# A change to a kernel

A Trainium2 kernel in raw Bass. Each change is traced through the code before it is run; then its result is given, and at the end why.

## The inputs

From the reference program:

~~~python
kernel_name = 'mk_macaron_d1_jaxref_r8_1c9702'
_drawn_inputs = setup_inputs
def setup_inputs(seed: int=0):
    np.random.seed(seed)
    _w = jnp.asarray
    def _L0_attn_setup():
        import jax, jax.numpy as jnp
        import numpy as np
        DIM_Q = 128
        DIM_K = 128
        DIM_V = 128
        OUT_DIM = 128
        B, N = (4, 256)
        def _layer_norm(h, gamma, beta, eps=1e-05):
            mu = jnp.mean(h, axis=-1, keepdims=True)
            var = jnp.mean(jnp.square(h - mu), axis=-1, keepdims=True)
            return (h - mu) * jax.lax.rsqrt(var + eps) * gamma + beta
        key = jax.random.key(seed)
        ks = jax.random.split(key, 8)
        s_in = 1.0 / np.sqrt(DIM_Q)
        s_v = 1.0 / np.sqrt(DIM_V)
        return {'x': jax.random.normal(ks[0], (B, N, DIM_Q), dtype=jnp.float32), 'Wq': jax.random.normal(ks[1], (DIM_Q, DIM_K), dtype=jnp.float32) * s_in, 'Wk': jax.random.normal(ks[2], (DIM_Q, DIM_K), dtype=jnp.float32) * s_in, 'Wv': jax.random.normal(ks[3], (DIM_Q, DIM_V), dtype=jnp.float32) * s_in, 'Wfc': jax.random.normal(ks[4], (DIM_V, OUT_DIM), dtype=jnp.float32) * s_v, 'bfc': jax.random.normal(ks[5], (OUT_DIM,), dtype=jnp.float32) * 0.02, 'gamma': jnp.ones((DIM_V,), dtype=jnp.float32), 'beta': jnp.zeros((DIM_V,), dtype=jnp.float32)}
    _L0_attn_in = _L0_attn_setup()
    def _L0_ffn_setup():
        import jax, jax.numpy as jnp
        import numpy as np
        TOP_K = 2
        EPS = 1e-09
        key = jax.random.key(seed)
        ks = jax.random.split(key, 6)
        B, T, D, H, E = (4, 256, 128, 256, 8)
        x = jax.random.normal(ks[0], (B, T, D), dtype=jnp.float32)
        Wg = jax.random.normal(ks[1], (E, D), dtype=jnp.float32) * 0.02
        W1 = jax.random.normal(ks[2], (E, 2 * H, D), dtype=jnp.float32) * 0.02
        b1 = jax.random.normal(ks[3], (E, 2 * H), dtype=jnp.float32) * 0.02
        Wo = jax.random.normal(ks[4], (D, H), dtype=jnp.float32) * 0.02
        bo = jax.random.normal(ks[5], (D,), dtype=jnp.float32) * 0.02
        return {'x': x, 'Wg': Wg, 'W1': W1, 'b1': b1, 'Wo': Wo, 'bo': bo}
    _L0_ffn_in = _L0_ffn_setup()
    _d = {'L0_attn_x': _L0_attn_in['x'], 'L0_attn_Wq': _L0_attn_in['Wq'], 'L0_attn_Wk': _L0_attn_in['Wk'], 'L0_attn_Wv': _L0_attn_in['Wv'], 'L0_attn_Wfc': _L0_attn_in['Wfc'], 'L0_attn_bfc': _L0_attn_in['bfc'], 'L0_attn_gamma': _L0_attn_in['gamma'], 'L0_attn_beta': _L0_attn_in['beta'], 'L0_ffn_Wg': _L0_ffn_in['Wg'], 'L0_ffn_W1': _L0_ffn_in['W1'], 'L0_ffn_b1': _L0_ffn_in['b1'], 'L0_ffn_Wo': _L0_ffn_in['Wo'], 'L0_ffn_bo': _L0_ffn_in['bo']}
    _x0 = _d['L0_attn_x']
    _d['L0_attn_x'] = jax.random.normal(jax.random.fold_in(jax.random.key(seed), 1), (4, 1024, 128), dtype=_x0.dtype)
    del _x0
    return _d
def setup_inputs(seed=0):
    import zlib
    import numpy as np
    out = dict(_drawn_inputs(seed))
    spreads = {'L0_attn_gamma': (1.0, 0.2), 'L0_attn_beta': (0.0, 0.1)}
    factors = {'L0_attn_bfc': 3.532,
     'L0_ffn_Wg': 3.706,
     'L0_ffn_W1': 3.194,
     'L0_ffn_b1': 8.0,
     'L0_ffn_Wo': 3.161}
    for name, (base, spread) in spreads.items():
        noise = np.random.default_rng([zlib.crc32(name.encode()), seed]).standard_normal(out[name].shape)
        drawn = base * np.exp(spread * noise) if base else spread * noise
        out[name] = jnp.asarray(drawn.astype(out[name].dtype))
    for name, factor in factors.items():
        out[name] = (out[name] * factor).astype(out[name].dtype)
    return out
~~~

## The kernel

This version passes the check below. Parts that the changes do not touch are left out, as marked.

~~~python
from contextlib import ExitStack
import concourse.bass as bass
from concourse import mybir
F32 = mybir.dt.float32
F32R = mybir.dt.float32r
U32 = mybir.dt.uint32
ALU = mybir.AluOpType
ACT = mybir.ActivationFunctionType
AX = mybir.AxisListType
P = 128
LN_EPS = 1e-05
TOPK_EPS = 1e-09
MASKED = -1e30
RING = 4
CREDIT = 1
class Chain:
    def __init__(self, eng, sem):
        self.eng, self.sem, self.base, self.n = eng, sem, 0, 0
    def step(self, ins):
        ins.then_inc(self.sem, 1)
        self.n += 1
    def wait(self):
        self.eng.wait_ge(self.sem, self.base + self.n)
def wait_for(eng, sem, count):
    if not (isinstance(count, int) and count <= 0):
        eng.wait_ge(sem, count)
def pT_count(n):
    return sum(t // 4 + 1 for t in range(max(n, 0)))
def pv_before(g):
    n = 0
    while pT_count(n + 1) <= g:
        n += 1
    return n + 1
SIDE = {(4, 0): ("xT", 0), (5, 0): ("q", 0), (5, 1): ("k", 0), (6, 0): ("xT", 1), (6, 1): ("yT", 0),
        (7, 0): ("v", 0), (7, 1): ("fc", 0), (8, 0): ("q", 1), (8, 1): ("k", 1), (9, 1): ("v", 1),
        (10, 1): ("yT", 1), (11, 1): ("fc", 1)}
PROJECTIONS = [("q", 0), ("k", 0), ("v", 0), ("q", 1), ("k", 1), ("v", 1)]
FIRST_UNITS = [("xT", 0), ("xT", 1)] + PROJECTIONS
OWN = ("yT", "fc")
AHEAD = 4
def macaron_kernel(nc, x_in, wq, wk, wv, wfc, bfc, gamma, beta, wg, w1, b1, wo, bo, out):
    B, N, D = x_in.shape
    E, H2, _ = w1.shape
    H = H2 // 2
    HC = H // P
    TILES = B * N // P
    MT = 4
    MACROS = TILES // MT
    BT = N // P
    SCALE = 1.0 / float(D) ** 0.5
    assert D == P and H2 == 512 and E == 8 and BT == 2 * MT
    x_tiles = x_in.rearrange("b (t p) d -> p (b t) d", p=P)
    out_tiles = out.rearrange("b (t p) d -> p (b t) d", p=P)
    with ExitStack() as ctx:
        def sb(name, shape, dt=F32):
            return ctx.enter_context(nc.sbuf_tensor(name, shape, dt))
        def ps(name, shape):
            return ctx.enter_context(nc.psum_tensor(name, shape, F32))
        def sem(name):
            return ctx.enter_context(nc.semaphore(name))
        x = sb("x", [P, TILES, D])
        ident = sb("ident", [P, P])
        ident_r = sb("ident_r", [P, P], F32R)
        causal_f = sb("causal_f", [P, P])
        causal_r = sb("causal_r", [P, P], F32R)
        expert_no = sb("expert_no", [P, MT, E])
        minus_half = sb("minus_half", [P, TILES])
        ln_eps = sb("ln_eps", [P, TILES])
        bo_rows = sb("bo_rows", [P, D])
        bfc_rows = sb("bfc_rows", [P, D])
        gamma_col = sb("gamma_col", [P, 1])
        beta_col = sb("beta_col", [P, 1])
        last_col = sb("last_col", [P, E * MT])
        w1_rows = sb("w1_rows", [P, E * MT, D])
        b1_rows = sb("b1_rows", [E * MT, P])
        wg_rows = sb("wg_rows", [E, D])
        wo_rows = sb("wo_rows", [D, H])
        sq_raw = sb("sq_raw", [P, 4, D])
        w1_h = sb("w1_h", [P, E, H2], F32R)
# ... lines 80 to 143 left out
        yn = sb("yn", [P, MT, D])
        yT = sb("yT", [P, MT * P])
        yT_h = sb("yT_h", [P, MT * P], F32R)
        yT_l = sb("yT_l", [P, MT * P], F32R)
        x_bfc = sb("x_bfc", [P, MT, D])
        ps_h = ps("ps_h", [P, RING, 512])
        ps_t = ps("ps_t", [P, 512])
# ... lines 151 to 156 left out
        names = """x_first x_rest w1_in0 w1_in1 w1_in2 w1_in3 b1_in small_in sq_in rows_in const_id const_ones
# ... lines 158 to 160 left out
            x_stat a_stat a_rstd a_xn a_xT a_xh a_xl pj_done pj_hi pj_lo vf_done sc_done max_done exp_done
            pT_done ph_done pl_done pv_done yrow_done y_stat y_rs yn_done yT_done yt_done yh_done yl_done
            fc_done xb_done xa_done out_done dve_chain pool_chain""".split()
        S = {n: sem(n) for n in names}
        block = ctx.enter_context(nc.Block())
        @block.sync
        def _(sp):
            w1_blocks = w1.rearrange("e (j p) d -> p (e j) d", p=P)
            sp.dma_start(x[:, 0:MT, :], x_tiles[:, 0:MT, :]).then_inc(S["x_first"], 16)
            for c in range(4):
                cs = slice(c * 2 * MT, (c + 1) * 2 * MT)
                sp.dma_start(w1_rows[:, cs, :], w1_blocks[:, cs, :]).then_inc(S[f"w1_in{c}"], 16)
            sp.dma_start(x[:, MT:TILES, :], x_tiles[:, MT:TILES, :]).then_inc(S["x_rest"], 16)
            for m in range(MACROS):
                sp.wait_ge(S["x_done"], CREDIT + TILES + MT * (m + 1))
                sp.dma_start(out_tiles[:, m * MT:(m + 1) * MT, :], x[:, m * MT:(m + 1) * MT, :])\
                    .then_inc(S["out_done"], 16)
            sp.wait_ge(S["out_done"], 16 * MACROS)
        def pool_rstd(pool, chain, var, eps_out, result, done):
            n = var.shape[1]
            chain.step(pool.tensor_tensor(eps_out, var, ln_eps[:, 0:n], ALU.add))
            chain.wait()
            pool.tensor_tensor(result, eps_out, minus_half[:, 0:n], ALU.pow).then_inc(done, 1)
# ... lines 184 to 221 left out
        def at(n, b):
            return (b + 1, n - BT) if n >= BT else (b, n)
        def begun(b):
            return not (isinstance(b, int) and b < 0)
        def slot(b, size):
            return (b % 2) * size
        def side_unit(n, b, more, place):
            u = SIDE.get((n, place))
            if u and begun(b) and (more or u[0] in OWN):
                return u, (b if u[0] in OWN else b + 1)
            return None
        def part(t, lo, n):
            return t[:, lo:lo + n] if isinstance(lo, int) else t[:, bass.ds(lo, n)]
        @block.gpsimd
        def _(pool):
# ... lines 237 to 252 left out
            def prep(mg):
                pool.wait_ge(S["stat_done"], mg + 1)
                wait_for(pool, S["xn_done"], mg)
                pool_rstd(pool, chain, mean_var[:, :, 1], var_eps[:, :], rstd[:, :], S["rstd_done"])
            def residual(k, tg, tile):
                pool.wait_ge(S["bo_done"], tg + 1)
                wait_for(pool, S["x_done"], CREDIT + tg - 2)
                xt = x[:, tile:tile + 1, :] if isinstance(tile, int) else x[:, bass.ds(tile, 1), :]
                t = k % MT
                pool.tensor_tensor(resid[:, (k // MT) % 2, t:t + 1, :], xt, bo_comb[:, t:t + 1, :], ALU.add)\
                    .then_inc(S["resid_done"], 1)
# ... lines 264 to 270 left out
            def make_step(phase):
                def step(k, tg, mg, nxt):
                    residual(k, tg, tg - phase * TILES)
                    g = gated[:, k % 2]
                    for e in range(2, E, 2):
                        pool.wait_ge(S["gated_done"], E * tg + e + 2)
                        chain.step(pool.tensor_tensor(g[:, 0:2, :], g[:, 0:2, :], g[:, e:e + 2, :], ALU.add))
                        chain.wait()
                    wait_for(pool, S["gT_done"], CREDIT + tg - 1)
                    pool.tensor_tensor(g_sum[:, k % 2, :], g[:, 0, :], g[:, 1, :], ALU.add)\
                        .then_inc(S["gsum_done"], 1)
                    if k % MT == 0 and nxt is not None:
                        prep(mg + 1)
                return step
# ... lines 285 to 289 left out
            def half_norm(b, j):
                wait_for(pool, S["a_xT"], 2 * b + j - 1)
                tile = b * BT + j * MT
                mean, inv = ((t[:, tile:tile + MT] if isinstance(b, int) else t[:, bass.ds(tile, MT)])
                             for t in (b_mean_var[:, :, 0], b_rstd[:, :]))
                rows = x[:, tile:tile + MT, :] if isinstance(b, int) else x[:, bass.ds(tile, MT), :]
                chain.step(pool.tensor_tensor(xn_half[:, j, :, :], rows,
                                              mean[:, :, None].to_broadcast([P, MT, D]), ALU.subtract))
                chain.wait()
                pool.tensor_tensor(xn_half[:, j, :, :], xn_half[:, j, :, :],
                                   inv[:, :, None].to_broadcast([P, MT, D]), ALU.mult).then_inc(S["a_xn"], 1)
            def v_sum(b, j):
                pool.wait_ge(S["pj_lo"], CREDIT + 6 * b + 3 * j + 3)
                pool.wait_ge(S["xa_done"], CREDIT + (2 * b - 2 if not isinstance(b, int) else max(2 * b - 2, 0)))
                lo = slot(b, BT * D) + j * MT * D
                pool.tensor_tensor(part(v_f, lo, MT * D), part(v_h, lo, MT * D).bitcast(F32),
                                   part(v_l, lo, MT * D).bitcast(F32), ALU.add).then_inc(S["vf_done"], 1)
            def add_bfc(b, j):
                wait_for(pool, S["xa_done"], CREDIT + 2 * b + j)
                pool.tensor_tensor(x_bfc[:, :, :], x[:, bass.ds(b * BT + j * MT, MT), :],
                                   bfc_rows[:, None, :].to_broadcast([P, MT, D]), ALU.add)\
                    .then_inc(S["xb_done"], 1)
            def y_rstd_of(b, j):
                pool.wait_ge(S["y_stat"], 2 * b + j + 1)
                wait_for(pool, S["yn_done"], CREDIT + 2 * b + j)
                pool_rstd(pool, chain, y_mean_var[:, :, 1], y_var_eps[:, :], y_rstd[:, :], S["y_rs"])
            def step_a(n, b, more):
                if n == 4 and more:
                    half_norm(b + 1, 0)
                    half_norm(b + 1, 1)
                if n == 4:
                    y_rstd_of(b, 0)
                    add_bfc(b, 0)
                if n == 7 and more:
                    v_sum(b + 1, 0)
                if n == 8 and begun(b):
                    y_rstd_of(b, 1)
                    add_bfc(b, 1)
                if n == 10 and begun(b):
                    v_sum(b + 1, 1)
            half_norm(0, 0)
# ... lines 331 to 339 left out
        def _(act):
            for name in ("exp_done", "yh_done"):
                act.sem_inc(S[name], CREDIT)
            act.dma_start(wg_rows[:, :], wg).then_inc(S["small_in"], 16)
# ... lines 344 to 348 left out
            act.dma_start(bfc_rows[:, :], bfc.rearrange("(a d) -> a d", a=1).to_broadcast([P, D]))\
                .then_inc(S["rows_in"], 16)
            act.dma_start(gamma_col[:, :], gamma.rearrange("(p a) -> p a", a=1)).then_inc(S["rows_in"], 16)
            act.dma_start(beta_col[:, :], beta.rearrange("(p a) -> p a", a=1)).then_inc(S["rows_in"], 16)
            def xh(mg, parity):
                act.wait_ge(S["xT_done"], mg + 1)
                if not (isinstance(mg, int) and mg < 2):
                    act.wait_ge(S["h_done"], CREDIT + 4 * E * (mg - 1))
                act.activation(xT_h[:, parity, :], ps_t[:, :], ACT.Copy).then_inc(S["xh_done"], 1)
            def sigmoids(mg):
                act.wait_ge(S["below_done"], mg + 1)
                wait_for(act, S["comb_done"], mg)
                act.activation(sig_pos[:, :, :], below_max[:, :, :], ACT.Sigmoid)
                act.activation(sig_neg[:, :, :], below_max[:, :, :], ACT.Sigmoid, scale=-1.0)\
                    .then_inc(S["sig_done"], 1)
            def bo_part(k, tg, mg):
                if k % MT == 0:
                    act.wait_ge(S["comb_done"], mg + 1)
                wait_for(act, S["resid_done"], CREDIT + tg - 1)
                t = k % MT
                act.activation(bo_comb[:, t, :], bo_rows[:, :], ACT.Copy, scale=comb_sum[:, (k // MT) % 2, t:t + 1])\
                    .then_inc(S["bo_done"], 1)
            def gh(tg):
                act.wait_ge(S["gT_done"], CREDIT + tg + 1)
                wait_for(act, S["y_done"], CREDIT + tg)
                act.activation(gT_h[:, :], ps_g[:, 0:HC * P], ACT.Copy).then_inc(S["gh_done"], 1)
            def step(k, tg, mg, nxt):
                for e in range(E):
                    n = E * tg + e
                    act.wait_ge(S["h_done"], CREDIT + n + 1)
                    wait_for(act, S["gated_done"], n - RING + 1)
                    act.activation(gate[:, e % RING, :], ps_h[:, e % RING, H:2 * H], ACT.Sigmoid)\
                        .then_inc(S["gate_done"], 1)
                    if e == 1:
                        bo_part(k, tg, mg)
                    if e == 6 and k > 0:
                        gh(tg - 1)
                    if nxt is not None:
                        if k % MT == 2 and e == 4:
                            xh(mg + 1, (k // MT + 1) % 2)
                        if k % MT == 3 and e == 4:
                            sigmoids(mg + 1)
            xh(0, 0)
            for e in range(E):
                act.wait_ge(S["w_tp"], e + 1)
                act.activation(w1_h[:, e, :], ps_h[:, e % RING, :], ACT.Copy).then_inc(S["w_hi"], 1)
                if e == 0:
                    act.wait_ge(S["wg_tp"], 1)
                    act.activation(wg_h[:, :], ps_lg[:, 0:E], ACT.Copy).then_inc(S["wg_hi"], 1)
            act.wait_ge(S["wo_tp"], 1)
            act.activation(wo_h[:, :, :], ps_y[:, 0:HC * D].rearrange("p (c d) -> p c d", c=HC), ACT.Copy)\
                .then_inc(S["wo_hi"], 1)
            act.wait_ge(S["sq_in"], 64)
            act.activation(sq_h[:, :, :], sq_raw[:, :, :], ACT.Copy).then_inc(S["sq_hi"], 1)
            act.wait_ge(S["const_id"], 4)
            act.activation(ident_r[:, :], ident[:, :], ACT.Copy).then_inc(S["sq_hi"], 1)
            act.activation(causal_r[:, :], causal_f[:, :], ACT.Copy).then_inc(S["sq_hi"], 1)
            act.wait_ge(S["rows_in"], 64)
            sigmoids(0)
            ffn_steps(0, step, None, act.Fori)
            gh(TILES - 1)
            def side(u, b, bank=ps_t[:, :]):
                what, j = u
                if what == "xT":
                    act.wait_ge(S["a_xT"], 2 * b + j + 1)
                    wait_for(act, S["pj_done"], CREDIT + 6 * b)
                    act.activation(xT_h[:, j, :], bank, ACT.Copy).then_inc(S["a_xh"], 1)
                elif what == "yT":
                    act.wait_ge(S["yt_done"], CREDIT + 2 * b + j + 1)
                    wait_for(act, S["fc_done"], CREDIT + 2 * b + j)
                    act.activation(yT_h[:, :], yT[:, :], ACT.Copy).then_inc(S["yh_done"], 1)
                else:
                    u = PROJECTIONS.index((what, j))
                    act.wait_ge(S["pj_done"], CREDIT + 6 * b + u + 1)
                    if what == "q":
                        wait_for(act, S["sc_done"], BT * b - (4 if j == 0 else 0))
                        dst = q_h[:, j * 512:(j + 1) * 512]
                    else:
                        wait_for(act, S["pv_done"], CREDIT + BT * (b - 1))
                        if what == "v":
                            wait_for(act, S["vf_done"], CREDIT + 2 * (b - 1))
                        dst = part(k_h if what == "k" else v_h, slot(b, N) + j * 512, 512)
                    act.activation(dst, bank, ACT.Copy).then_inc(S["pj_hi"], 1)
            def exp_tile(b, i):
                act.wait_ge(S["max_done"], BT * b + i + 1)
                wait_for(act, S["pT_done"], CREDIT + 12 * b + (pT_count(i - 1) if i >= 2 else pT_count(i + 7) - 12))
                wait_for(act, S["yrow_done"], CREDIT + BT * b + (i - BT + 1 if i < AHEAD else 0))
                keys = (i + 1) * P
                s = ps_h[:, 2 * (i % 2):2 * (i % 2) + 2, :].rearrange("p a c -> p (a c)")[:, 0:keys]
                act.activation(probs[:, i % 2, 0:keys], s, ACT.Exp, bias=neg_max[:, i:i + 1], scale=SCALE,
                               accum_out=row_sum[:, i:i + 1]).then_inc(S["exp_done"], 1)
            def pT_high(b, i):
                for c in range(i // 4 + 1):
                    g = pT_count(i) + c
                    w = min(4, i + 1 - 4 * c) * P
                    act.wait_ge(S["pT_done"], CREDIT + 12 * b + g + 1)
                    wait_for(act, S["pv_done"], CREDIT + BT * b + (pv_before(g - 4) if g >= 4 else
                                                                  pv_before(g + 8) - BT))
                    act.activation(pT_h[:, g % 4, 0:w], ps_p[g % 2][:, 0:w], ACT.Copy).then_inc(S["ph_done"], 1)
            def step_a(n, b, more):
                if n + 1 < BT or more:
                    exp_tile(*at(n + 1, b))
                first, second = (side_unit(n, b, more, place) for place in (0, 1))
                if first:
                    side(*first)
                pT_high(*at(n, b))
                if second and second[0][0] != "fc":
                    side(*second)
            act.wait_ge(S["h_done"], CREDIT + E * TILES)
            for n, u in enumerate(FIRST_UNITS):
                side(u, 0, first_banks[n])
            exp_tile(0, 0)
            attention_steps(step_a, None, act.Fori)
            side(("yT", 1), B - 1)
            xh(MACROS, 0)
            sigmoids(MACROS)
            ffn_steps(1, step, None, act.Fori)
            gh(2 * TILES - 1)
        @block.tensor
        def _(pe):
            for name in ("gT_done", "h_done", "y_done", "pj_done", "pv_done", "pT_done", "fc_done", "yT_done"):
                pe.sem_inc(S[name], CREDIT)
            def product(dst, a_h, a_l, b_h, b_l, masked=None):
                pe.matmul(dst, a_h, b_h, start=True, stop=False)
                if masked is not None:
                    pe.matmul(masked, ident_r[:, :], causal_r[:, :], start=False, stop=False)
                pe.matmul(dst, a_h, b_l, start=False, stop=False)
                return pe.matmul(dst, a_l, b_h, start=False, stop=True)
            def transpose_rows(rows, done):
                for t in range(MT):
                    last = pe.transpose(ps_t[:, t * P:(t + 1) * P], rows(t), ident[:, :])
                last.then_inc(done, 1)
            def xT(mg):
                pe.wait_ge(S["xn_done"], mg + 1)
                wait_for(pe, S["xl_done"], mg)
                transpose_rows(lambda t: xn[:, t, :], S["xT_done"])
            def router(mg, parity):
                pe.wait_ge(S["xl_done"], mg + 1)
                wait_for(pe, S["lgc_done"], mg)
                for t in range(MT):
                    ts = slice(t * P, (t + 1) * P)
                    last = product(ps_lg[:, t * E:(t + 1) * E], xT_h[:, parity, ts], xT_l[:, parity, ts],
                                   wg_h[:, :], wg_l[:, :])
                last.then_inc(S["lg_done"], 1)
            def gT(k, tg):
                pe.wait_ge(S["gsum_done"], CREDIT + tg + 1)
                wait_for(pe, S["gl_done"], CREDIT + tg)
                for c in range(HC):
                    last = pe.transpose(ps_g[:, c * P:(c + 1) * P], g_sum[:, k % 2, c * P:(c + 1) * P], ident[:, :])
                last.then_inc(S["gT_done"], 1)
            def down(tg):
                pe.wait_ge(S["gl_done"], CREDIT + tg + 1)
                wait_for(pe, S["x_done"], CREDIT + tg)
                for c in range(HC):
                    cs = slice(c * P, (c + 1) * P)
                    pe.matmul(ps_y[:, 0:D], gT_h[:, cs], wo_h[:, c, :], start=c == 0, stop=False)
                    pe.matmul(ps_y[:, 0:D], gT_h[:, cs], wo_l[:, c, :], start=False, stop=False)
                    last = pe.matmul(ps_y[:, 0:D], gT_l[:, cs], wo_h[:, c, :], start=False, stop=c == HC - 1)
                last.then_inc(S["y_done"], 1)
            def step(k, tg, mg, nxt):
                for e in range(E):
                    n = E * tg + e
                    wait_for(pe, S["gated_done"], n - RING + 1)
                    if k == 0 and isinstance(tg, int) and tg == 0:
                        pe.wait_ge(S["w_lo"], min(e + RING + 1, E))
                    ts = slice((k % MT) * P, (k % MT + 1) * P)
                    product(ps_h[:, e % RING, :], xT_h[:, (k // MT) % 2, ts], xT_l[:, (k // MT) % 2, ts],
                            w1_h[:, e, :], w1_l[:, e, :]).then_inc(S["h_done"], 1)
                    if e == 2 and k > 1:
                        down(tg - 2)
                    if nxt is not None:
                        if k % MT == 2 and e == 2:
                            xT(mg + 1)
                        if k % MT == 3 and e == 1:
                            router(mg + 1, (k // MT + 1) % 2)
                    if e == 6 and k > 0:
                        gT(k - 1, tg - 1)
            def last_tiles(phase):
                end = (phase + 1) * TILES
                down(end - 2)
                gT(7, end - 1)
                down(end - 1)
            pe.wait_ge(S["const_id"], 4)
            pe.wait_ge(S["b1_in"], 16)
            pe.transpose(ps_g[:, 0:E * MT], b1_rows[:, :], ident[0:E * MT, 0:E * MT]).then_inc(S["b1_t"], 1)
            xT(0)
            pe.wait_ge(S["wprep"], 2)
            pe.transpose(ps_lg[:, 0:E], wg_rows[:, :], ident[0:E, 0:E]).then_inc(S["wg_tp"], 1)
            for e in range(E):
                pe.wait_ge(S["w1_sub_dve" if e // 2 % 2 else "w1_sub_pool"], e // 4 + 1)
                pe.wait_ge(S["b1_put"], e // 2 + 1)
                if e >= RING:
                    pe.wait_ge(S["w_lo"], e - RING + 1)
                for j in range(MT):
                    last = pe.transpose(ps_h[:, e % RING, j * P:(j + 1) * P], w1_rows[:, e * MT + j, :], ident[:, :])
                last.then_inc(S["w_tp"], 1)
                if e == 1:
                    pe.wait_ge(S["wg_lo"], 1)
                    router(0, 0)
            pe.wait_ge(S["small_in"], 32)
            for c in range(HC):
                last = pe.transpose(ps_y[:, c * D:(c + 1) * D], wo_rows[:, c * P:(c + 1) * P], ident[:, :])
            last.then_inc(S["wo_tp"], 1)
            ffn_steps(0, step, None, pe.Fori)
            last_tiles(0)
            def read_out(u, b):
                what, j = u
                if what == "xT":
                    wait_for(pe, S["a_xl"], 2 * b + j + 1)
                elif what == "yT":
                    pe.wait_ge(S["yt_done"], CREDIT + 2 * b + j + 1)
                elif what == "fc":
                    pe.wait_ge(S["xa_done"], CREDIT + 2 * b + j + 1)
                else:
                    pe.wait_ge(S["pj_lo"], CREDIT + 6 * b + PROJECTIONS.index(u) + 1)
            def bank_free(u, b, more):
                order = [v for v in SIDE.values() if more or v[0] in OWN]
                if u == order[0]:
                    read_out(PROJECTIONS[-1], b)
                    wait_for(pe, S["xa_done"], CREDIT + 2 * b)
                else:
                    before = order[order.index(u) - 1]
                    read_out(before, b if before[0] in OWN else b + 1)
            def side(u, b, bank=ps_t[:, :]):
                what, j = u
                if what in ("xT", "yT"):
                    if what == "xT":
                        pe.wait_ge(S["a_xn"], 2 * b + j + 1)
                        source = xn_half[:, j]
                    else:
                        pe.wait_ge(S["yn_done"], CREDIT + 2 * b + j + 1)
                        source = yn
                    for t in range(MT):
                        last = pe.transpose(bank[:, t * P:(t + 1) * P], source[:, t, :], ident[:, :])
                    last.then_inc(S["a_xT" if what == "xT" else "yT_done"], 1)
                    return
                if what == "fc":
                    pe.wait_ge(S["yl_done"], CREDIT + 2 * b + j + 1)
                    rows_h, rows_l, n, done = yT_h, yT_l, 3, S["fc_done"]
                else:
                    pe.wait_ge(S["a_xl"], 2 * b + j + 1)
                    rows_h, rows_l, n, done = xT_h[:, j, :], xT_l[:, j, :], "qkv".find(what), S["pj_done"]
                if what in ("v", "fc"):
                    for t in range(MT):
                        ts = slice(t * P, (t + 1) * P)
                        last = product(bank[:, ts], rows_h[:, ts], rows_l[:, ts], sq_h[:, n, :], sq_l[:, n, :])
                else:
                    last = product(bank[:, :], sq_h[:, n, :], sq_l[:, n, :], rows_h, rows_l)
                last.then_inc(done, 1)
            def scores(b, i):
                pe.wait_ge(S["pj_lo"], CREDIT + 6 * b + (2 if i < MT else 5))
                wait_for(pe, S["exp_done"], CREDIT + BT * b + i - 1)
                ns = slice(i * P, (i + 1) * P)
                for c in range(i // 4 + 1):
                    w = min(4, i + 1 - 4 * c) * P
                    lo = slot(b, N) + c * 512
                    bank = ps_h[:, 2 * (i % 2) + c, :]
                    last = product(bank[:, 0:w], q_h[:, ns], q_l[:, ns], part(k_h, lo, w), part(k_l, lo, w),
                                   bank[:, w - P:w] if c == i // 4 else None)
                last.then_inc(S["sc_done"], 1)
            def probs_T(b, i):
                pe.wait_ge(S["exp_done"], CREDIT + BT * b + i + 1)
                for c in range(i // 4 + 1):
                    g = pT_count(i) + c
                    wait_for(pe, S["pl_done"], 12 * b + g - 1)
                    for kb in range(4 * c, min(4 * c + 4, i + 1)):
                        o = (kb - 4 * c) * P
                        last = pe.transpose(ps_p[g % 2][:, o:o + P], probs[:, i % 2, kb * P:(kb + 1) * P], ident[:, :])
                    last.then_inc(S["pT_done"], 1)
            def pv(b, i):
                wait_for(pe, S["yrow_done"], CREDIT + BT * b + i)
                pe.wait_ge(S["pj_lo"], CREDIT + 6 * b + (3 if i < MT else 6))
                for kb in range(i + 1):
                    g = pT_count(i) + kb // 4
                    if kb % 4 == 0:
                        pe.wait_ge(S["pl_done"], 12 * b + g + 1)
                    o = (kb % 4) * P
                    a_h, a_l = pT_h[:, g % 4, o:o + P], pT_l[:, g % 4, o:o + P]
                    lo = slot(b, N) + kb * D
                    pe.matmul(ps_y[:, 0:D], a_h, part(v_h, lo, D), start=kb == 0, stop=False)
                    pe.matmul(ps_y[:, 0:D], a_h, part(v_l, lo, D), start=False, stop=False)
                    last = pe.matmul(ps_y[:, 0:D], a_l, part(v_h, lo, D), start=False, stop=kb == i)
                last.then_inc(S["pv_done"], 1)
            def step_a(n, b, more):
                def side_at(place):
                    unit = side_unit(n, b, more, place)
                    if unit:
                        bank_free(unit[0], b, more)
                        side(*unit)
                side_at(0)
                probs_T(*at(n, b))
                if n + 2 < BT or more:
                    scores(*at(n + 2, b))
                side_at(1)
                if (n != BT or begun(b)):
                    pv(*at(n - 1, b))
            pe.wait_ge(S["comb_done"], MACROS)
            pe.wait_ge(S["x_done"], CREDIT + TILES)
            pe.wait_ge(S["sq_hi"], 3)
            pe.wait_ge(S["sq_lo"], 1)
            for n, u in enumerate(FIRST_UNITS):
                side(u, 0, first_banks[n])
            scores(0, 0)
            read_out(PROJECTIONS[-1], 0)
            scores(0, 1)
            attention_steps(step_a, None, pe.Fori)
            pv(B - 1, BT - 1)
            for u in (("yT", 1), ("fc", 1)):
                bank_free(u, B - 1, False)
                side(u, B - 1)
            pe.wait_ge(S["xa_done"], CREDIT + 2 * B)
            xT(MACROS)
            router(MACROS, 0)
            ffn_steps(1, step, None, pe.Fori)
            last_tiles(1)
        @block.vector
        def _(dve):
            chain = Chain(dve, S["dve_chain"])
            for name in ("gl_done", "x_done", "yrow_done", "xa_done", "yn_done", "pj_lo", "yt_done", "yl_done"):
                dve.sem_inc(S[name], CREDIT)
            def low(dst, src, high, done):
                dve.tensor_tensor(dst, src, high.bitcast(F32), ALU.subtract).then_inc(done, 1)
            def tile_of_x(t, cols=D):
                return x[:, t:t + 1, 0:cols] if isinstance(t, int) else x[:, bass.ds(t, 1), 0:cols]
            def statistics(tile0, t):
                if t < MT:
                    chain.step(dve.bn_stats(stats[:, t, :], tile_of_x(tile0 + t)))
                    return
                chain.wait()
                dve.tensor_copy(wait_carrier[:, :], stats[:, 0, 0:1])
                for t in range(MT):
                    last = dve.bn_aggr(mean_var[:, t, :], stats[:, t, :])
                last.then_inc(S["stat_done"], 1)
            def normalise(mg, tile0, t):
                if t == 0:
                    dve.wait_ge(S["rstd_done"], mg + 1)
                    wait_for(dve, S["xT_done"], mg)
                ins = dve.tensor_scalar(xn[:, t:t + 1, 0:D - 1], tile_of_x(tile0 + t, D - 1),
                                        mean_var[:, t, 0:1], rstd[:, t:t + 1], ALU.subtract, ALU.mult)
                if t == MT - 1:
                    ins.then_inc(S["xn_done"], 1)
            def x_low(mg, parity, half):
                if half == 0:
                    dve.wait_ge(S["xh_done"], mg + 1)
                cs = slice(half * 2 * P, (half + 1) * 2 * P)
                ins = dve.tensor_tensor(xT_l[:, parity, cs], ps_t[:, cs], xT_h[:, parity, cs].bitcast(F32),
                                        ALU.subtract)
                if half == 1:
                    ins.then_inc(S["xl_done"], 1)
# ... lines 698 to 749 left out
            def g_low(tg):
                dve.wait_ge(S["gh_done"], tg + 1)
                low(gT_l[:, :], ps_g[:, 0:HC * P], gT_h[:, :], S["gl_done"])
            def finish(k, tg, mg, tile):
                dve.wait_ge(S["y_done"], CREDIT + tg + 1)
                dve.wait_ge(S["resid_done"], CREDIT + tg + 1)
                dve.tensor_tensor(tile_of_x(tile), ps_y[:, None, 0:D],
                                  resid[:, (k // MT) % 2, k % MT:k % MT + 1, :], ALU.add).then_inc(S["x_done"], 1)
            def finished_statistics(tile):
                dve.wait_ge(S["x_done"], CREDIT + tile + 1)
                dst = b_stats[:, tile:tile + 1, :] if isinstance(tile, int) else b_stats[:, bass.ds(tile, 1), :]
                dve.bn_stats(dst, tile_of_x(tile)).then_inc(S["x_stat"], 1)
            def make_step(phase):
                def step(k, tg, mg, nxt):
# ... lines 764 to 766 left out
                    for e in range(E):
# ... lines 768 to 772 left out
                        if nxt is not None:
                            parity = (k // MT + 1) % 2
                            if k % MT == 0 and e <= MT:
                                statistics(nxt * MT, e)
                            if k % MT == 1 and e >= MT:
                                normalise(mg + 1, nxt * MT, e - MT)
                            if k % MT == 2 and e >= 6:
                                x_low(mg + 1, parity, e - 6)
                            if k % MT == 3:
                                for part_no in ((), (), (1,), (2,), (3, 4), (), (5, 6, 7), (8, 9, 10, 11))[e]:
                                    route(part_no, mg + 1, parity)
                        if e == 6 and k > 0:
                            g_low(tg - 1)
                        if e == 4 and k > 1:
                            finish(k - 2, tg - 2, mg if k % MT > 1 else mg - 1, tg - 2 - phase * TILES)
                        if e == 5 and k > 1 and phase == 0:
                            finished_statistics(tg - 2)
                return step
            def last_tiles(phase):
                end = (phase + 1) * TILES
                m = (phase + 1) * MACROS - 1
                finish(6, end - 2, m, TILES - 2)
                g_low(end - 1)
                finish(7, end - 1, m, TILES - 1)
# ... lines 797 to 806 left out
                dve.tensor_copy(last_col[:, cs], w1_rows[:, cs, D - 1]).then_inc(S["last_col"], 1)
                dve.wait_ge(S["last_col"], c + 1)
                if c % 2:
                    dve.tensor_tensor(w1_rows[:, cs, 0:D - 1], w1_rows[:, cs, 0:D - 1],
                                      last_col[:, cs, None].to_broadcast([P, 2 * MT, D - 1]),
                                      ALU.subtract).then_inc(S["w1_sub_dve"], 1)
                if c == 0:
                    dve.wait_ge(S["wprep"], 1)
                    dve.memset(wg_rows[:, D - 1:D], 0.0).then_inc(S["wprep"], 1)
                    dve.wait_ge(S["setup_dve"], 1)
                    for t in range(MT):
                        normalise(0, 0, t)
                    dve.wait_ge(S["b1_t"], 1)
                dve.tensor_copy(w1_rows[:, cs, D - 1], ps_g[:, cs]).then_inc(S["b1_put"], 1)
            for half in range(2):
                x_low(0, 0, half)
            for e in range(E):
                dve.wait_ge(S["w_hi"], e + 1)
                low(w1_l[:, e, :], ps_h[:, e % RING, :], w1_h[:, e, :], S["w_lo"])
                if e == 0:
                    dve.wait_ge(S["wg_hi"], 1)
                    low(wg_l[:, :], ps_lg[:, 0:E], wg_h[:, :], S["wg_lo"])
            dve.wait_ge(S["wo_hi"], 1)
            low(wo_l[:, :, :], ps_y[:, 0:HC * D].rearrange("p (c d) -> p c d", c=HC), wo_h[:, :, :], S["wo_lo"])
            dve.wait_ge(S["const_ones"], 2 + E)
            for part_no in range(1, 12):
                route(part_no, 0, 0)
            dve.wait_ge(S["sq_hi"], 1)
            low(sq_l[:, :, :], sq_raw[:, :, :], sq_h[:, :, :], S["sq_lo"])
            dve.wait_ge(S["x_rest"], 16)
            ffn_steps(0, make_step(0), chain, dve.Fori)
            last_tiles(0)
            finished_statistics(TILES - 2)
            finished_statistics(TILES - 1)
            dve.wait_ge(S["x_stat"], TILES)
            for t in range(TILES):
                last = dve.bn_aggr(b_mean_var[:, t, :], b_stats[:, t, :])
            last.then_inc(S["a_stat"], 1)
            def side(u, b, bank=ps_t[:, :]):
                what, j = u
                if what == "xT":
                    dve.wait_ge(S["a_xh"], 2 * b + j + 1)
                    low(xT_l[:, j, :], bank, xT_h[:, j, :], S["a_xl"])
                elif what == "yT":
                    dve.wait_ge(S["yT_done"], CREDIT + 2 * b + j + 1)
                    wait_for(dve, S["yl_done"], CREDIT + 2 * b + j)
                    dve.tensor_scalar(yT[:, :], bank, gamma_col[:, :], beta_col[:, :], ALU.mult, ALU.add)\
                        .then_inc(S["yt_done"], 1)
                elif what == "fc":
                    finish_x(b, j)
                else:
                    n = PROJECTIONS.index(u)
                    dve.wait_ge(S["pj_hi"], 6 * b + n + 1)
                    if what == "q":
                        hi, lo = (t[:, j * 512:(j + 1) * 512] for t in (q_h, q_l))
                    else:
                        pair = (k_h, k_l) if what == "k" else (v_h, v_l)
                        hi, lo = (part(t, slot(b, N) + j * 512, 512) for t in pair)
                    low(lo, bank, hi, S["pj_lo"])
            def y_low(b, j):
                dve.wait_ge(S["yh_done"], CREDIT + 2 * b + j + 1)
                low(yT_l[:, :], yT[:, :], yT_h[:, :], S["yl_done"])
            def maximum(b, i):
                dve.wait_ge(S["sc_done"], BT * b + i + 1)
                keys = (i + 1) * P
                s = ps_h[:, 2 * (i % 2):2 * (i % 2) + 2, :].rearrange("p a c -> p (a c)")[:, 0:keys]
                chain.step(dve.tensor_reduce(row_max[:, i:i + 1], s, AX.X, ALU.max))
                chain.wait()
                dve.tensor_scalar(neg_max[:, i:i + 1], row_max[:, i:i + 1], -SCALE, None, ALU.mult)\
                    .then_inc(S["max_done"], 1)
            def pT_low(b, i):
                for c in range(i // 4 + 1):
                    g = pT_count(i) + c
                    w = min(4, i + 1 - 4 * c) * P
                    dve.wait_ge(S["ph_done"], 12 * b + g + 1)
                    low(pT_l[:, g % 4, 0:w], ps_p[g % 2][:, 0:w], pT_h[:, g % 4, 0:w], S["pl_done"])
            def rows(b, i):
                dve.wait_ge(S["exp_done"], CREDIT + BT * b + i + 1)
                chain.step(dve.reciprocal(row_inv[:, i:i + 1], row_sum[:, i:i + 1]))
                chain.wait()
                dve.wait_ge(S["pv_done"], CREDIT + BT * b + i + 1)
                dve.wait_ge(S["vf_done"], CREDIT + 2 * b + i // MT + 1)
                dve.scalar_tensor_tensor(out=y[:, i, :], in0=ps_y[:, 0:D], scalar=row_inv[:, i:i + 1],
                                         in1=part(v_f, slot(b, N) + i * D, D), op0=ALU.mult, op1=ALU.add)\
                    .then_inc(S["yrow_done"], 1)
                dve.wait_ge(S["yrow_done"], CREDIT + BT * b + i + 1)
                chain.step(dve.bn_stats(y_stats[:, i % MT, :], y[:, i, :]))
                if i % MT == MT - 1:
                    chain.wait()
                    dve.tensor_copy(wait_carrier[:, :], y_stats[:, 0, 0:1])
                    for t in range(MT):
                        last = dve.bn_aggr(y_mean_var[:, t, :], y_stats[:, t, :])
                    last.then_inc(S["y_stat"], 1)
            def y_norm(b, j):
                dve.wait_ge(S["y_rs"], 2 * b + j + 1)
                wait_for(dve, S["yT_done"], CREDIT + 2 * b + j)
                for t in range(MT):
                    last = dve.tensor_scalar(yn[:, t, :], y[:, j * MT + t, :], y_mean_var[:, t, 0:1],
                                             y_rstd[:, t:t + 1], ALU.subtract, ALU.mult)
                last.then_inc(S["yn_done"], 1)
            def finish_x(b, j):
                dve.wait_ge(S["fc_done"], CREDIT + 2 * b + j + 1)
                dve.wait_ge(S["xb_done"], 2 * b + j + 1)
                dve.tensor_tensor(x[:, bass.ds(b * BT + j * MT, MT), :],
                                  ps_t[:, :].rearrange("p (t d) -> p t d", t=MT), x_bfc[:, :, :], ALU.add)\
                    .then_inc(S["xa_done"], 1)
            def step_a(n, b, more):
                def side_at(place):
                    unit = side_unit(n, b, more, place)
                    if unit:
                        side(*unit)
                side_at(0)
                pT_low(*at(n, b))
                if n + 2 < BT or more:
                    maximum(*at(n + 2, b))
                if n == 5:
                    y_norm(b, 0)
                if n == 9 and begun(b):
                    y_norm(b, 1)
                side_at(1)
                if (n != BT or begun(b)):
                    rows(*at(n - 1, b))
                if n == 6 or n == 10 and begun(b):
                    y_low(b, (n - 6) // 4)
            for n, u in enumerate(FIRST_UNITS):
                side(u, 0, first_banks[n])
            maximum(0, 0)
            maximum(0, 1)
            attention_steps(step_a, chain, dve.Fori)
            rows(B - 1, BT - 1)
            y_norm(B - 1, 1)
            side(("yT", 1), B - 1)
            y_low(B - 1, 1)
            side(("fc", 1), B - 1)
            dve.wait_ge(S["xa_done"], CREDIT + 2 * B)
            for t in range(MT + 1):
                statistics(0, t)
            for t in range(MT):
                normalise(MACROS, 0, t)
            for half in range(2):
                x_low(MACROS, 0, half)
            for part_no in range(1, 12):
                route(part_no, MACROS, 0)
            ffn_steps(1, make_step(1), chain, dve.Fori)
            last_tiles(1)
_INS = ["L0_attn_x", "L0_attn_Wq", "L0_attn_Wk", "L0_attn_Wv", "L0_attn_Wfc", "L0_attn_bfc", "L0_attn_gamma",
        "L0_attn_beta", "L0_ffn_Wg", "L0_ffn_W1", "L0_ffn_b1", "L0_ffn_Wo", "L0_ffn_bo"]
def kernel(**inputs):
    import numpy as _np
    import concourse.bacc as _bacc
    from concourse import mybir as _mybir
    from concourse.bass_utils import run_bass_kernel_spmd as _run
    nc = _bacc.Bacc("TRN2", target_bir_lowering=False, num_devices=1)
    arrays, args = {}, []
    for name in _INS:
        a = _np.ascontiguousarray(inputs[name])
        arrays[f"in_{name}_dram"] = a
        args.append(nc.dram_tensor(f"in_{name}_dram", a.shape, _mybir.dt.from_np(a.dtype), kind="ExternalInput").ap())
    shape = inputs["L0_attn_x"].shape
    args.append(nc.dram_tensor("out_0_dram", shape, _mybir.dt.float32, kind="ExternalOutput").ap())
    macaron_kernel(nc, *args)
    r = _run(nc, [arrays], core_ids=[0])
    return r.results[0]["out_0_dram"]
~~~

## The check

Each version is built for the chip and then run in the instruction-level simulator with its race detector on. The run must end, and the outputs must be finite and agree with the reference within bounds. A version can fail by a data race, a semaphore race, a deadlock, NaN or inf, wrong values, a read of memory that it has not written, or a refusal by the build. The simulator fills memory that was never written with NaN and refuses most reads of bytes that still belong to an earlier tile.

## Change 1, to the kernel above

~~~diff
--- before.py
+++ after.py
@@ -32,7 +32,7 @@
         n += 1
     return n + 1
 SIDE = {(4, 0): ("xT", 0), (5, 0): ("q", 0), (5, 1): ("k", 0), (6, 0): ("xT", 1), (6, 1): ("yT", 0),
-        (7, 0): ("v", 0), (7, 1): ("fc", 0), (8, 0): ("q", 1), (8, 1): ("k", 1), (9, 1): ("v", 1),
+        (7, 0): ("v", 0), (7, 1): ("fc", 0), (8, 0): ("q", 1), (8, 2): ("k", 1), (9, 2): ("v", 1),
         (10, 1): ("yT", 1), (11, 1): ("fc", 1)}
 PROJECTIONS = [("q", 0), ("k", 0), ("v", 0), ("q", 1), ("k", 1), ("v", 1)]
 FIRST_UNITS = [("xT", 0), ("xT", 1)] + PROJECTIONS
@@ -414,9 +414,10 @@
                     wait_for(act, S["pj_done"], CREDIT + 6 * b)
                     act.activation(xT_h[:, j, :], bank, ACT.Copy).then_inc(S["a_xh"], 1)
                 elif what == "yT":
-                    act.wait_ge(S["yt_done"], CREDIT + 2 * b + j + 1)
+                    act.wait_ge(S["yT_done"], CREDIT + 2 * b + j + 1)
                     wait_for(act, S["fc_done"], CREDIT + 2 * b + j)
-                    act.activation(yT_h[:, :], yT[:, :], ACT.Copy).then_inc(S["yh_done"], 1)
+                    act.activation(yT_h[:, :], bank, ACT.Identity, bias=beta_col[:, :], scale=gamma_col[:, :])\
+                        .then_inc(S["yh_done"], 1)
                 else:
                     u = PROJECTIONS.index((what, j))
                     act.wait_ge(S["pj_done"], CREDIT + 6 * b + u + 1)
@@ -448,12 +449,13 @@
             def step_a(n, b, more):
                 if n + 1 < BT or more:
                     exp_tile(*at(n + 1, b))
-                first, second = (side_unit(n, b, more, place) for place in (0, 1))
+                first, *later = (side_unit(n, b, more, place) for place in range(3))
                 if first:
                     side(*first)
                 pT_high(*at(n, b))
-                if second and second[0][0] != "fc":
-                    side(*second)
+                for unit in later:
+                    if unit and unit[0][0] != "fc":
+                        side(*unit)
             act.wait_ge(S["h_done"], CREDIT + E * TILES)
             for n, u in enumerate(FIRST_UNITS):
                 side(u, 0, first_banks[n])
@@ -642,6 +644,7 @@
                 side_at(1)
                 if (n != BT or begun(b)):
                     pv(*at(n - 1, b))
+                side_at(2)
             pe.wait_ge(S["comb_done"], MACROS)
             pe.wait_ge(S["x_done"], CREDIT + TILES)
             pe.wait_ge(S["sq_hi"], 3)
@@ -848,10 +851,12 @@
                     dve.wait_ge(S["a_xh"], 2 * b + j + 1)
                     low(xT_l[:, j, :], bank, xT_h[:, j, :], S["a_xl"])
                 elif what == "yT":
-                    dve.wait_ge(S["yT_done"], CREDIT + 2 * b + j + 1)
+                    dve.wait_ge(S["yh_done"], CREDIT + 2 * b + j + 1)
                     wait_for(dve, S["yl_done"], CREDIT + 2 * b + j)
                     dve.tensor_scalar(yT[:, :], bank, gamma_col[:, :], beta_col[:, :], ALU.mult, ALU.add)\
                         .then_inc(S["yt_done"], 1)
+                    dve.wait_ge(S["yt_done"], CREDIT + 2 * b + j + 1)
+                    low(yT_l[:, :], yT[:, :], yT_h[:, :], S["yl_done"])
                 elif what == "fc":
                     finish_x(b, j)
                 else:
@@ -863,9 +868,6 @@
                         pair = (k_h, k_l) if what == "k" else (v_h, v_l)
                         hi, lo = (part(t, slot(b, N) + j * 512, 512) for t in pair)
                     low(lo, bank, hi, S["pj_lo"])
-            def y_low(b, j):
-                dve.wait_ge(S["yh_done"], CREDIT + 2 * b + j + 1)
-                low(yT_l[:, :], yT[:, :], yT_h[:, :], S["yl_done"])
             def maximum(b, i):
                 dve.wait_ge(S["sc_done"], BT * b + i + 1)
                 keys = (i + 1) * P
@@ -919,15 +921,12 @@
                 pT_low(*at(n, b))
                 if n + 2 < BT or more:
                     maximum(*at(n + 2, b))
-                if n == 5:
-                    y_norm(b, 0)
-                if n == 9 and begun(b):
-                    y_norm(b, 1)
                 side_at(1)
                 if (n != BT or begun(b)):
                     rows(*at(n - 1, b))
-                if n == 6 or n == 10 and begun(b):
-                    y_low(b, (n - 6) // 4)
+                if n == 5 or n == 9 and begun(b):
+                    y_norm(b, (n - 5) // 4)
+                side_at(2)
             for n, u in enumerate(FIRST_UNITS):
                 side(u, 0, first_banks[n])
             maximum(0, 0)
@@ -936,7 +935,6 @@
             rows(B - 1, BT - 1)
             y_norm(B - 1, 1)
             side(("yT", 1), B - 1)
-            y_low(B - 1, 1)
             side(("fc", 1), B - 1)
             dve.wait_ge(S["xa_done"], CREDIT + 2 * B)
             for t in range(MT + 1):
~~~

### Trace

1. Hunks in order.
- `SIDE`: k1 moves from (8,1) to (8,2), v1 from (9,1) to (9,2). The dictionary order stays.
- ACT `side`, yT: waits `yT_done`, reads `bank` (ps_t) with `gamma_col` and `beta_col`, writes `yT_h`, increments `yh_done`.
- ACT `step_a`: three places, the last two after `pT_high`.
- PE `step_a`: `side_at(2)` after `pv`.
- DVE `side`, yT: waits `yh_done`, writes `yT`, waits its own `yt_done`, writes `yT_l`.
- `y_low` goes, with its three calls.
- DVE `step_a`: `y_norm` moves behind `rows`, then `side_at(2)`.

2. Is the new activation legal? It reads fp32 PSUM and writes an F32R SBUF tile, as the Copy beside it does. Both [P,1] operands are SBUF columns. The Trainium skill's ScalarE page gives `func(scale * in + bias)` with per-partition pointer operands and lists identity as filler in every table set. The code already uses a pointer scale in `bo_part` and a pointer bias in `exp_tile`. Legal.

3. Are `gamma_col` and `beta_col` filled before ACT reads them? They arrive by DMAs that increment `rows_in`. ACT executes `act.wait_ge(S["rows_in"], 64)` before `sigmoids(0)`, well before attention. The other `rows_in` increments are partly left out, but 64 equals four DMAs of 16, three of them printed. That wait covers the new reader.

4. Values: ACT rounds `gamma*yn + beta` to F32R, perhaps with one fp32 rounding where DVE has two. `yT_l` is `yT - yT_h`, with `yT` still from DVE, so the difference goes into the low part. The sum in `product` still represents `yT`.

5. ps_t through yT, b=0, j=0, at n=6. PE waits for `a_xl` (xT1 read out) and `yn_done` >= 2, transposes, and raises `yT_done` to 2. ACT waits `yT_done` >= 2, reads, and raises `yh_done` to 2. DVE waits `yh_done` >= 2, so its read starts after ACT's and the bank has one reader at a time. DVE raises `yt_done` to 2. The next PE writer is v0 at (7,0); `bank_free` calls `read_out(("yT",0), b)`, which waits `yt_done` >= 2. That increment follows both reads. For j=1 every count is one higher; fc1 at (11,1) waits on the same chain. No bank conflict remains.

6. Does removing DVE's direct `yT_done` wait lose an order? ACT waits for it before producing `yh_done`, so it holds transitively.

7. WAR on `yT_h` and `yT_l`. ACT keeps `wait_for(act, S["fc_done"], CREDIT + 2 * b + j)`: all earlier fc products finished. Each fc waited `yl_done`, which follows DVE's read of the old `yT_h`. DVE writes `yT_l` only after `yh_done`, hence after that fc too. `yT` is now read only on DVE, and `yl_done` >= CREDIT+2b+j covers its previous read. Within the unit, `yT` is written and read back on one engine; the Trainium skill says DRAIN does not make that safe, and `dve.wait_ge(S["yt_done"], CREDIT + 2 * b + j + 1)` closes it.

8. Does fc still see both parts? It waits `yl_done` >= CREDIT+2b+j+1; that increment follows `yh_done`. Yes. `yl_done` now comes at step 6 (or 10), before the fc at step 7 (or 11).

9. `y_norm` moved. At n=5, `rows(b,4)` now runs first. It writes `y[:,4]` and `y_stats[:,0]`; `y_norm(b,0)` reads `y[:,0..3]`, `y_mean_var`, `y_rstd`. The aggregate is rewritten only by `rows(b,7)` at n=8. At n=9, `rows(b+1,0)` writes `y[:,0]`; `y_norm(b,1)` reads `y[:,4..7]`. The next aggregate is `rows(b+1,3)`, at n=4 of the following trip. Every `rows` waits its own `yrow_done` after writing y, and `y_rs` comes from Pool after `y_stat`. No overlap. The index `(n - 5) // 4` gives 0 and 1.

10. Could `y_norm` behind `rows` deadlock? At n=5 DVE waits `pv_done` for tile 4, which PE issues in step 5 after k0; the consumer of `yn_done` is PE's yT0 at step 6. Likewise at n=9: `rows(b+1,0)` needs `pv(b+1,0)` of PE step 9, and yT1 follows at step 10. Pool's `y_rstd_of(b,1)` at n=8 needs `y_stat` from `rows(b,7)`, issued earlier on DVE. No cycle.

11. Could yT on ACT stall the ring at n=6? PE reaches yT0 after `scores(b+1,0)`, which needs `exp_done` through tile b,6, run in ACT step 5. ACT reaches yT0 after `pT_high(b,6)`, with g=8 and 9; `pv_before(4)` = `pv_before(5)` = 5, so tiles 0..4, finished by PE step 5. DVE reaches it after `maximum(b+1,0)`, so ACT's next exponential has its maximum. The previous fc1 is at n=11 of the previous trip. No cycle.

12. k1 at place 2 of n=8. PE: q1, `probs_T(b+1,0)`, `scores(b+1,2)`, `pv(b,7)`, k1. ACT: exp(b+1,1), q1, `pT_high(b+1,0)`, k1. DVE: q1, `pT_low(b+1,0)`, `maximum(b+1,2)`, `rows(b,7)`, k1. `pv(b,7)` needs low parts made at step 7 and `rows(b,6)` of step 7; `rows(b,7)` needs `pv(b,7)`, ahead of k1 on PE. k1's ACT wait `pv_done` >= CREDIT+8b concerns the slot's older batch. All three agree in order.

13. v1 at n=9: PE issues `pv(b+1,0)`, then v1, whose `bank_free` waits the k1 `pj_lo` from DVE step 8. `pv(b+1,0)` needs `yrow_done` CREDIT+8(b+1), from `rows(b,7)` in DVE step 8. Consumers: `scores(b+1,4)` at n=10 needs count 5 (k1); Pool's `v_sum(b+1,1)` at n=10 needs count 6; `pv(b+1,4)` comes in the next trip. Each is later in order than its producer. `pj_done`, `pj_hi` and `pj_lo` keep the `PROJECTIONS` order, so the counts match.

14. Ends. For b=-1, `begun` returns False, so no unit runs. For b=B-1 with `more` False, only the `OWN` units remain; PE's waits for yT0 and fc0 are as before the change. The epilogue runs `rows`, `y_norm`, yT1 (which now contains the low part), fc1, so dropping `y_low(B-1, 1)` loses no `yl_done`. The bodies of `attention_steps` and Pool's tail are left out; no chain step was added or removed, so the chain counts are unaffected.

15. Weighing: no fault was found. The riskiest new access is ACT's read of ps_t beside DVE's read of the same bank; DVE's wait on `yh_done` and PE's wait on `yt_done` in `read_out` close it. The forecast is a pass.

Verdict before the run: it passes the check (chance of passing: 91 in 100).

### Result

The version passed the check.

## Why change 1 passed

A near version failed with a data race:

~~~text
PsumBankConflict: PSUM bank conflict (core 0): DVE READ(ps_t) and the earlier Activation READ(ps_t) both use PSUM bank 4, partitions 0-31, and nothing orders them: the earlier instruction is Activation instruction #398 and engine DVE is only synchronized with Activation instructions through #397.
Prior Instruction I-2121 : ACT Activation wait:S[fc_done]>=R[Activation_tmp_2118] out=[dt.float32r@yT_h_set:[[512, 128], [1, 512]]] in=[dt.float32@ps_t_set:[[512, 128], [1, 512]], dt.float32@beta_col_set:[[1, 128], [1, 1]], dt.float32@gamma_col_set:[[1, 128], [1, 1]], 0] func=ActivationFunctionType.Identity  update:S[yh_done]++1
[cut]
~~~

From that version to this one:

~~~diff
--- before.py
+++ after.py
@@ -559,5 +559,4 @@
                     wait_for(pe, S["a_xl"], 2 * b + j + 1)
                 elif what == "yT":
-                    pe.wait_ge(S["yh_done"], CREDIT + 2 * b + j + 1)
                     pe.wait_ge(S["yt_done"], CREDIT + 2 * b + j + 1)
                 elif what == "fc":
@@ -853,8 +852,10 @@
                     low(xT_l[:, j, :], bank, xT_h[:, j, :], S["a_xl"])
                 elif what == "yT":
-                    dve.wait_ge(S["yT_done"], CREDIT + 2 * b + j + 1)
+                    dve.wait_ge(S["yh_done"], CREDIT + 2 * b + j + 1)
                     wait_for(dve, S["yl_done"], CREDIT + 2 * b + j)
                     dve.tensor_scalar(yT[:, :], bank, gamma_col[:, :], beta_col[:, :], ALU.mult, ALU.add)\
                         .then_inc(S["yt_done"], 1)
+                    dve.wait_ge(S["yt_done"], CREDIT + 2 * b + j + 1)
+                    low(yT_l[:, :], yT[:, :], yT_h[:, :], S["yl_done"])
                 elif what == "fc":
                     finish_x(b, j)
@@ -868,7 +869,4 @@
                         hi, lo = (part(t, slot(b, N) + j * 512, 512) for t in pair)
                     low(lo, bank, hi, S["pj_lo"])
-            def y_low(b, j):
-                dve.wait_ge(S["yh_done"], CREDIT + 2 * b + j + 1)
-                low(yT_l[:, :], yT[:, :], yT_h[:, :], S["yl_done"])
             def maximum(b, i):
                 dve.wait_ge(S["sc_done"], BT * b + i + 1)
@@ -929,6 +927,4 @@
                 if n == 5 or n == 9 and begun(b):
                     y_norm(b, (n - 5) // 4)
-                if n == 6 or n == 10 and begun(b):
-                    y_low(b, (n - 6) // 4)
                 side_at(2)
             for n, u in enumerate(FIRST_UNITS):
@@ -940,5 +936,4 @@
             y_norm(B - 1, 1)
             side(("yT", 1), B - 1)
-            y_low(B - 1, 1)
             side(("fc", 1), B - 1)
             dve.wait_ge(S["xa_done"], CREDIT + 2 * B)
~~~

The tightest place is bank `ps_t`, which now has two readers for the yT unit: ACT's `act.activation(yT_h[:, :], bank, ACT.Identity, ...)` and DVE's `dve.tensor_scalar(yT[:, :], bank, ...)`. Two engines reading one PSUM bank and quadrant at once is a conflict: the message reports READ against READ, and the PSUM skill page counts reads against reads.

DVE's `dve.wait_ge(S["yh_done"], CREDIT + 2 * b + j + 1)` keeps it right. ACT's activation increments `yh_done` on completion, so DVE reads only afterwards; that also implies `yT_done`, which ACT awaited.

In the near version DVE waited on `yT_done` instead, the same PE increment ACT waits for. Nothing then held one read behind the other. The message names exactly this: DVE READ(ps_t) against the Activation READ(ps_t) of the Identity instruction updating `yh_done`, with DVE synchronized only through Activation #397, one short of #398.

The bank's next writer is protected too: `read_out` waits `yt_done`, whose DVE increment follows `yh_done`. The near version's extra `yh_done` wait in `read_out` ordered PE behind ACT but not DVE behind ACT, and became redundant. `yT_l` follows on DVE after the wait on `yt_done`, so `yT` is complete when read back.

On a chip. No chip run of this version is shown, and a pass in the simulator leaves that open.

The trace in hindsight. The forecast was right. Step 5 decided it: DVE waits `yh_done`, so ACT's and DVE's reads of `ps_t` are serial, and `yt_done` frees the bank for PE. Step 15 named that same pair, and the near version's message confirms it as the fragile place. Recounted: at b=0, j=0 the threshold is 2; in step 11, `pT_count(6)` is 8, so g is 8 and 9, and `pv_before` of 4 and 5 is 5. In step 12, `pv_done` >= CREDIT+8b agrees with `CREDIT + BT * (b - 1)` called with b+1. One count is off: step 1 speaks of three calls of `y_low`, but the diff removes two, one of which served both n=6 and n=10; no later step rests on that count. Steps 3 and 14 touch left-out lines (one `rows_in` DMA, `attention_steps`); the pass settles those doubts for the simulator only.

To carry over. When a change gives a PSUM bank and quadrant a second reading engine, check that one read is held behind the other's completion, for instance by a wait on its semaphore, not merely behind the producer's, and that the next writer's wait follows both reads.
